# A change to a kernel

A Trainium2 kernel in raw Bass. Each change is traced through the code before it is run; then its result is given, and at the end why.

## The inputs

From the reference program:

~~~python
kernel_name = 'mk_vit_tower_d2_tok_img256_r4_f50cce'
~~~

The reference program's inputs, by name, type and shape:

~~~text
x: float32 [16, 3, 128, 128]
L0_tok_conv_w: float32 [64, 3, 16, 16]
L0_tok_conv_b: float32 [64]
L0_tok_ln_w: float32 [64]
L0_tok_ln_b: float32 [64]
L0_tok_qkv_w: float32 [192, 64]
L0_tok_qkv_b: float32 [192]
L0_tok_proj_w: float32 [64, 64]
L0_tok_proj_b: float32 [64]
L0_tok_ff_w1: float32 [256, 64]
L0_tok_ff_b1: float32 [256]
L0_tok_ff_w2: float32 [64, 256]
L0_tok_ff_b2: float32 [64]
L0_attn_ln_gamma: float32 [64]
L0_attn_ln_beta: float32 [64]
L0_attn_Wq: float32 [64, 64]
L0_attn_bq: float32 [64]
L0_attn_Wk: float32 [64, 64]
L0_attn_bk: float32 [64]
L0_attn_Wv: float32 [64, 64]
L0_attn_bv: float32 [64]
L0_attn_Wpos: float32 [64, 64]
L0_attn_u_bias: float32 [4, 16]
L0_attn_v_bias: float32 [4, 16]
L0_attn_Wout: float32 [64, 64]
L0_attn_bout: float32 [64]
L0_ffn_gate_w: float32 [64, 16]
L0_ffn_gate_b: float32 [16]
L0_ffn_w1: float32 [16, 64, 128]
L0_ffn_b1: float32 [16, 128]
L0_ffn_w2: float32 [16, 128, 64]
L0_ffn_b2: float32 [16, 64]
L0_ffn_gamma: float32 [64]
L0_ffn_beta: float32 [64]
L1_attn_w_qkv: float32 [192, 64]
L1_attn_w_proj: float32 [64, 64]
L1_attn_qn_w: float32 [2]
L1_attn_kn_w: float32 [2]
L1_ffn_ln1_w: float32 [64]
L1_ffn_ln2_w: float32 [64]
L1_ffn_wq: float32 [64, 64]
L1_ffn_wk: float32 [32, 64]
L1_ffn_wv: float32 [32, 64]
L1_ffn_wo: float32 [64, 64]
L1_ffn_router_w: float32 [8, 64]
L1_ffn_w1: float32 [8, 170, 64]
L1_ffn_w2: float32 [8, 64, 170]
L1_ffn_w3: float32 [8, 170, 64]
~~~

## The kernel

This version passes the check below. Parts that the changes do not touch are left out, as marked.

~~~python
from contextlib import ExitStack
import numpy as np
import concourse.bass as bass
from concourse import mybir
F32 = mybir.dt.float32
BF16 = mybir.dt.bfloat16
F32R = mybir.dt.float32r
U16 = mybir.dt.uint16
U32 = mybir.dt.uint32
ALU = mybir.AluOpType
ACT = mybir.ActivationFunctionType
AX = mybir.AxisListType
B, C, IMG, PATCH = 16, 3, 128, 16
D = 64
S = (IMG // PATCH) ** 2
NB = B // 2
NT = NB * S
NQ = NT // 128
KC = C * PATCH * PATCH // 128
FF = 256
E0, F0 = 16, 128
E1, F1 = 8, 170
H1ROWS = E1 * F1
# ... lines 24 to 31 stand in the diff
    "third": [("gate", 2 * E0), ("gate_b", E0), ("iota", E0), ("b2", 128), ("b1", E0), ("gamma", D), ("beta", D),
              ("wqk2", 256), ("wv2", 2 * D), ("wp2", 128), ("maskr", 8), ("maskg", 4), ("cols2", 4),
              ("wq3", 128), ("wqs3", 128), ("wk3", 128), ("wks3", 128), ("wv3", 2 * D), ("wo3", 128),
              ("rope_c", S), ("rope_s", S), ("router", 2 * E1)],
    "half": [("identb", 128), ("causal", 512), ("eye3", 2 * E0), ("sel1", 2 * H1ROWS)],
}
COL0 = ["conv_b", "ln_w", "ln_b", "ff_b1a", "ff_b1b", "ff_b2"]
COL1 = ["bq0", "bk0", "bv0", "bp0", "gamma1", "beta1", "bq1", "bk1", "bv1", "u1", "v1"]
# ... lines 40 to 46 stand in the diff
        sems = {}
        def sem(name):
            if name not in sems:
                sems[name] = ctx.enter_context(nc.semaphore(name))
            return sems[name]
        P = [ctx.enter_context(nc.psum_tensor(f"bank{i}", [128, 512], F32)) for i in range(8)]
        pos_scratch = nc.dram_tensor("pos_scratch", [2, NB // 2, 8, (S + 1) * S], F32, kind="Internal").ap()
        xt = sb("xt", [128, KC, 2 * NT])
        pk = {n: sb(f"pack_{n}", [128, width(n)], U16 if n == "half" else F32) for n in PACKS}
        w = {}
        for n, items in PACKS.items():
            at = 0
            for name, cols in items:
                w[name] = pk[n][:, at:at + cols].bitcast(BF16) if n == "half" else pk[n][:, at:at + cols]
                at += cols
        col = {}
        for base, names in (("cols0", COL0), ("cols1", COL1), ("cols2", COL2)):
            for i, name in enumerate(names):
                col[name] = w[base][:, i:i + 1]
        ident = w["ident"]
# ... lines 67 to 75 left out
            return sb(name, [128, NT])
        conv_t, xn0, h0_t, a0_t, h1_t, h2_t = (big(n) for n in ("conv_t", "xn0", "h0_t", "a0_t", "h1_t", "h2_t"))
        centred, xn = big("centred"), big("xn")
        hid = [sb(f"hid{i}", [128, NT]) for i in range(4)]
        pe_b = sb("pe_b", [128, S])
        stats = sb("stats", [128, 8, 6])
        mv = sb("mv", [128, 8, 2])
# ... lines 83 to 89 stand in the diff
        R = [sb(f"R{i}", [128, 512]) for i in range(2)]
        L = [qv_bd[:, 4 * i:4 * i + 4, :] for i in range(2)]
        cen_s = [sb(f"cen_s{i}", [128, 512]) for i in range(2)]
        prob = [sb(f"prob{i}", [128, 512]) for i in range(2)]
        prob_t = [sb(f"prob_t{i}", [128, 512]) for i in range(2)]
        rowmax = [sb(f"rowmax{i}", [128, 8]) for i in range(2)]
        rowsum = [sb(f"rowsum{i}", [128, 32]) for i in range(2)]
# ... lines 97 to 104 left out
        p_pos = sb("p_pos", [128, 4, S])
        pos_all = sb("pos_all", [128, 4, 8, S + 1])
        shifted_all = sb("shifted_all", [128, 4, 8, S])
# ... lines 108 to 123 left out
        gates3 = sb("gates3", [128, NQ, 128], BF16)
# ... lines 125 to 159 left out
        attn1 = Attn(4, 1.0 / 8.0, V4, w["mask4"],
                     dict(q=4, k_psum=2, k=1, v_psum=1, v=2, keys=4, context=4, context_t=4, context_sb=1), shift=True)
        attn2 = Attn(8, 1.0 / np.sqrt(2.0), V32, w["maskr"],
                     dict(q=2, k=1, v_psum=1, v=4, context=NB, context_t=NB, context_sb=1), units=4 * NB)
        attn3 = Attn(4, 1.0 / 4.0, V4, w["mask4"],
                     dict(q=2, k=1, v_psum=1, v=2, keys=4, context=4, context_t=4, context_sb=1), causal=True)
        N32 = 4 * NB
# ... lines 167 to 173 stand in the diff
                     "egap", "gates", "gates3", "gates_turned", "gates3_turned", "gates_sb",
                     "up0", "gate_b0", "relu0", "hid0", "moe0_out", "z", "z_turned", "h4",
                     "xb_n", "xb_turned", "xb", "qk_psum", "sq", "ms", "root", "qk_n", "qk_turned",
                     "ops2", "ot", "ots", "on", "h5_psum", "h5", "xc_n", "xc_turned", "xc", "x_n",
                     "rope_psum", "rope_q", "x2_psum", "x2", "fin", "f_n", "f_turned", "f",
                     "gate1_psum", "shift1", "exp1", "gates1", "gates31", "gates1_turned", "gates1_sb",
                     "a1", "b1", "g1", "silu1", "hid1", "moe1_out", "o_sb", "o_turned", "out_ready"):
            sem(name)
        for n in range(2):
            for what in ("up", "gelu", "down"):
                sem(f"ffn{n}_{what}")
        s_x = [sem(f"patches{k}") for k in range(KC)]
        s_pos_out = [sem(f"pos_out{i}") for i in range(4)]
        s_pos_in = [sem(f"pos_in{i}") for i in range(4)]
        block = ctx.enter_context(nc.Block())
        @block.sync
        def _(sp):
# ... lines 191 to 196 stand in the diff
            sp.dma_start(w2_sb[:], moe0_w2).then_inc(sems["moe0_down"], 16)
            sp.dma_start(d1_sb[:], moe1_w2).then_inc(sems["moe1_down"], 16)
            sp.wait_ge(sems["conv"], 1)
            for h in range(2):
                sp.dma_start(raw0[64 * h:64 * h + 64, :], moe0_w1).then_inc(sems["moe0"], 16)
            for h in range(2):
                sp.dma_start(raw1[64 * h:64 * h + 64, 0:H1ROWS], moe1_w1).then_inc(sems["moe1"], 16)
                sp.dma_start(raw1[64 * h:64 * h + 64, H1ROWS:2 * H1ROWS], moe1_w3).then_inc(sems["moe1"], 16)
            for u in range(4):
                sp.wait_ge(sems["pos_sb"], u + 1)
                for h in range(2):
                    sp.dma_start(pos_scratch[h, u].rearrange("g (i t) -> i g t", t=S + 1),
                                 pos_sb[u][64 * h:64 * h + 64]).then_inc(s_pos_out[u], 16)
            for u in range(4):
                sp.wait_ge(s_pos_out[u], 32)
                for h in range(2):
                    sp.dma_start(shifted[u][64 * h:64 * h + 64],
                                 pos_scratch[h, u][:, S:].rearrange("g (i t) -> i g t", t=S)
                                 ).then_inc(s_pos_in[u], 16)
            sp.wait_ge(sems["out_ready"], 1)
            sp.dma_start(out, out_n[:]).then_inc(sems["out"], 16)
            sp.wait_ge(sems["out"], 16)
        @block.tensor
        def _(pe):
            mm = nc.tensor.matmul
            def turn(dst, src):
                for q in range(NQ):
                    last = nc.tensor.transpose(dst[:, 128 * q:128 * q + 128], src[:, 128 * q:128 * q + 128], ident)
                return last
            def ffn(n, src):
                banks = [P[i] for i in (2, 3, 4, 5)]
                for f in range(2):
                    for h in range(2):
                        lhs = w["up_lo" if h == 0 else "up_hi"][:, 128 * f:128 * f + 128]
                        mm(banks[2 * f + h][:], lhs, src[:], start=True, stop=True).then_inc(sems[f"ffn{n}_up"], 1)
                for f in range(2):
                    for h in range(2):
                        pe.wait_ge(sems[f"ffn{n}_gelu"], 2 * f + h + 1)
                        last = mm(P[7][64 * h:64 * h + 64, :], w["down"][:, D * f:D * f + D], hid[2 * f + h][:],
                                  start=(f == 0), stop=(f == 1))
                last.then_inc(sems[f"ffn{n}_down"], 1)
            def values(a, src, wv):
                for b in range(NB):
                    for o in range(2):
                        last = mm(P[7][64 * o:64 * o + 64, D * b:D * b + D], src[:, S * b:S * b + S],
                                  wv[:, D * o:D * o + D], start=True, stop=True)
                last.then_inc(a.s("v_psum"), 1)
            def context_t(a, u, images):
                a.wait(pe, "context", u + 1)
                for n, b in enumerate(images):
                    for h in range(2):
                        last = mm(P[6][64 * h:64 * h + 64, S * b:S * b + S], ctx_n[u % 2][:, D * n:D * n + D],
                                  ident[:, 64 * h:64 * h + 64], start=True, stop=True)
                last.then_inc(a.s("context_t"), 1)
            def turn_probs(a, u):
# ... lines 252 to 254 left out
                for x in range(4):
                    last = nc.tensor.transpose(P[2 + u % 2][:, 128 * x:128 * x + 128],
                                               prob[u % 2][:, 128 * x:128 * x + 128], ident)
                last.then_inc(a.s("turned"), 1)
            def attention(a):
                wide = 2 * (a.hd + 1)
                for step in range(a.units + 4):
                    u = step
                    if u < a.units:
# ... lines 264 to 268 left out
                        cols = 512 // a.per
                        for n in range(a.per):
                            if a.causal:
                                mm(P[u % 2][:, cols * n:cols * n + cols], identb, w["causal"][:, 0:cols],
                                   start=True, stop=False)
                            last = mm(P[u % 2][:, cols * n:cols * n + cols], q_bd[:, a.per * u + n, :],
                                      R[u % 2][:, cols * n:cols * n + cols], start=not a.causal, stop=True)
# ... lines 276 to 301 left out
            pe.wait_ge(sems["second"], 16)
            mm(P[6][:, 0:S], w["wpos"][0:64, :], w["pe_s"][0:64, :], start=True, stop=True).then_inc(sems["setup_pos"], 1)
            pe.wait_ge(sems["first"], 16)
            for k in range(KC):
                pe.wait_ge(s_x[k], 16)
                for h in range(2):
                    last = mm(P[0][64 * h:64 * h + 64, :], w["conv_w"][:, D * k:D * k + D],
                              xt[:, k, NT * h:NT * h + NT], start=(k == 0), stop=(k == KC - 1))
            last.then_inc(sems["conv"], 1)
            pe.wait_ge(sems["conv_t"], 1)
            turn(P[1], conv_t).then_inc(sems["conv_n"], 1)
# ... lines 313 to 318 stand in the diff
            mm(P[4][:], w["wq0"], a0_t[:], start=True, stop=True).then_inc(attn0.s("k_psum"), 1)
            mm(P[5][:], w["wk0"], a0_t[:], start=True, stop=True).then_inc(attn0.s("k_psum"), 1)
            values(attn0, a0_t, w["wv0"])
            attention(attn0)
            attn0.wait(pe, "context_sb", 2)
            mm(P[0][:], w["wp0"], ctx_t[:], start=True, stop=True).then_inc(sems["h1_psum"], 1)
            pe.wait_ge(sems["h1"], 1)
            ffn(1, h1_t)
# ... lines 327 to 360 left out
            for q in range(NQ):
                last = nc.tensor.transpose(P[6][0:32, 128 * q:128 * q + 128],
                                           gates[:, 2 * q:2 * q + 2, :].rearrange("p a b -> p (a b)"), ident)
# ... lines 364 to 405 left out
            for o in range(2):
                for q in range(NQ):
                    last = nc.tensor.transpose(P[4 + o][:, 128 * q:128 * q + 128], qk_n[:, q, o, :], ident)
                last.then_inc(sems["qk_turned"], 1)
            a = attn2
            for step in range(N32 + 7):
# ... lines 412 to 437 left out
                if 0 <= u < N32 and u % 4 == 3:
# ... lines 439 to 442 left out
                    for g in range(4):
                        last = nc.tensor.transpose(P[7][:, 128 * g:128 * g + 128],
                                                   out_ts[b % 2][:, 128 * g:128 * g + 128], ident)
# ... lines 446 to 499 left out
            pe.wait_ge(sems["o_sb"], 1)
            turn(P[0], o_t).then_inc(sems["o_turned"], 1)
        @block.scalar
        def _(act):
            ac = nc.scalar.activation
            def gelu(n):
                for i in range(4):
# ... lines 507 to 512 stand in the diff
                   ACT.Copy).then_inc(a.s("v"), 1)
            def attention(a, units):
                for step in range(units + 1):
                    u = step
                    if u < units:
                        a.wait(act, "centred", u + 1)
                        if u >= 2:
                            a.wait(act, "turned", u - 1)
                        ac(prob[u % 2][:], cen_s[u % 2][:], ACT.Exp, scale=a.scale).then_inc(a.s("probs"), 1)
                    u = step - 1
                    if 0 <= u < units:
# ... lines 524 to 526 left out
                        ac(prob_t[u % 2][:], P[2 + u % 2][:], ACT.Copy).then_inc(a.s("probs_t"), 1)
                        if units == N32 and u % 4 == 1 and u > 4:
                            gather(u // 4 - 1)
                if units == N32:
                    gather(NB - 1)
            def gather(b):
                attn2.wait(act, "mixed", 4 * b + 4)
# ... lines 534 to 543 stand in the diff
            ac(k_t[:], P[5][:], ACT.Identity, bias=col["bk0"]).then_inc(attn0.s("k"), 1)
            ac(q_bd[0:64, :, 0:64], heads(P[4][0:64, :], NB), ACT.Identity,
# ... lines 546 to 556 stand in the diff
            attn1.wait(act, "k_psum", 1)
            ac(qv_bd[0:64, :, 0:64], heads(P[4][0:64, :], NB), ACT.Identity,
               bias=bqv[0:64]).then_inc(attn1.s("q"), 1)
            ac(q_bd[0:64, :, 0:64], heads(P[4][0:64, :], NB), ACT.Identity,
               bias=bqu[0:64]).then_inc(attn1.s("q"), 1)
            attn1.wait(act, "k_psum", 2)
            ac(k_t[:], P[5][:], ACT.Identity, bias=col["bk1"]).then_inc(attn1.s("k"), 1)
            even_values(attn1)
            for u in range(4):
# ... lines 566 to 574 stand in the diff
            ac(egap[:], gap[:], ACT.Exp).then_inc(sems["egap"], 1)
            act.wait_ge(sems["gates_turned"], 1)
            ac(gates_t[:], P[6][0:32, :], ACT.Copy).then_inc(sems["gates_sb"], 1)
            UB = [P[0], P[1], P[5], P[6]]
            for i in range(2 * E0):
                act.wait_ge(sems["up0"], i + 1)
                if i >= 2:
# ... lines 582 to 587 stand in the diff
            for n in range(2):
                act.wait_ge(sems["qk_psum"], n + 1)
                ac(sq[:, 512 * n:512 * n + 512], P[2 + n][:], ACT.Square).then_inc(sems["sq"], 1)
            attn2.wait(act, "v_psum", 1)
            v_in = P[7][:].rearrange("p (b h g d) -> p b h g d", b=NB, h=2, d=2)
            v_out = V32.rearrange("p (b g) c -> p b g c", b=NB)
            for h in range(2):
# ... lines 595 to 618 stand in the diff
                if i >= 2:
                    act.wait_ge(sems["hid1"], i - 1)
                ac(relu_h[i % 2][0:rows, :], P[i % 2][0:rows, :], ACT.Silu).then_inc(sems["silu1"], 1)
            act.wait_ge(sems["moe1_out"], 1)
            ac(o_t[:], P[4][:], ACT.Copy).then_inc(sems["o_sb"], 1)
        @block.vector
        def _(dve):
            v = nc.vector
            steps = [0]
            def link(ins):
                steps[0] += 1
                ins.then_inc(sems["dve_step"], 1)
                dve.wait_ge(sems["dve_step"], steps[0])
            def link_all(ins):
                steps[0] += 1
                ins.then_inc(sems["dve_step"], 1)
            def moments(src):
                for g in range(8):
                    link_all(v.bn_stats(stats[:, g, :], src[:, D * g:D * g + D]))
                dve.wait_ge(sems["dve_step"], steps[0])
# ... lines 639 to 648 stand in the diff
                return v.tensor_tensor(heads(dst, 8), heads(centred[:], 8), over(r, D), ALU.mult)
            EPS = 1e-5
            def double_norm(src, dst, done, eps2):
                moments(src)
# ... lines 653 to 659 stand in the diff
                v.tensor_copy(a.V[64:128, :, a.hd + 1:2 * a.hd + 1],
                              P[7][64:128, :].rearrange("p (a b) -> p a b", b=a.hd)).then_inc(a.s("v"), 1)
            def centre_scores(a, u):
                a.wait(dve, "scores", u + 1)
                if u >= 2:
                    a.wait(dve, "probs", u - 1)
                src = P[u % 2][:]
                if a.shift:
                    dve.wait_ge(s_pos_in[u], 32)
                    src = cen_s[u % 2][:]
                    link(v.tensor_tensor(src, P[u % 2][:], shifted[u].rearrange("p g t -> p (g t)"), ALU.add))
                link(v.tensor_reduce(rowmax[u % 2][:], heads(src, 8), AX.X, ALU.max))
                v.tensor_tensor(heads(cen_s[u % 2][:], 8), heads(src, 8), over(rowmax[u % 2][:], S),
                                ALU.subtract).then_inc(a.s("centred"), 1)
            def normalise(a, u):
# ... lines 675 to 678 left out
                link(v.reciprocal(rowsum[u % 2][:, 0:8], o[:, :, a.hd]))
# ... lines 680 to 687 left out
            def one_hots(n, done):
# ... lines 689 to 691 left out
                dve.wait_ge(sems["dve_step"], steps[0])
                for k in range(2):
                    link_all(v.tensor_tensor(hot[k][:, :, 0:n], hot[k][:, :, 0:n], over(w12[:, :, k], n), ALU.mult))
                dve.wait_ge(sems["dve_step"], steps[0])
# ... lines 696 to 698 left out
            def split3(n, done):
# ... lines 700 to 703 left out
                link(v.tensor_copy(part(0), g))
                link(v.tensor_tensor(r, g, part(0), ALU.subtract))
                link(v.tensor_copy(part(1), r))
                v.tensor_tensor(part(2), r, part(1), ALU.subtract).then_inc(sems[done], 1)
            def split_x(src, ready, done):
# ... lines 709 to 712 left out
                dve.wait_ge(sems["dve_step"], steps[0])
                for h in range(2):
                    p, other = slice(64 * h, 64 * h + 64), slice(64 - 64 * h, 128 - 64 * h)
                    v.tensor_tensor(x_split[h][other, :], src[p, :], x_split[h][p, :].bitcast(F32),
                                    ALU.subtract).then_inc(sems[done], 1)
            dve.wait_ge(sems["second"], 16)
            dve.wait_ge(sems["setup_pos"], 1)
            v.tensor_tensor(p_pos[:], each(P[6][:, 0:S], 4), over(w["mask4"], S), ALU.mult).then_inc(sems["p_pos"], 1)
            dve.wait_ge(sems["conv_n"], 1)
# ... lines 722 to 728 stand in the diff
            v.scalar_tensor_tensor(out=heads(h0_t[:], NB), in0=heads(P[2][:], NB), scalar=col["ln_w"],
                                   in1=each(pe_b[:], NB), op0=ALU.mult, op1=ALU.add).then_inc(sems["h0"], 1)
            dve.wait_ge(sems["ffn0_down"], 1)
            v.tensor_scalar(a0_t[:], P[7][:], col["ff_b2"], None, ALU.add).then_inc(attn0.s("context_sb"), 1)
            dve.wait_ge(sems["zeros"], 5)
            attn0.wait(dve, "k_psum", 1)
            v.tensor_scalar(q_bd[64:128, :, 64:128], heads(P[4][64:128, :], NB), col["bq0"][64:128], None,
# ... lines 736 to 752 left out
                            ALU.add).then_inc(attn1.s("q"), 1)
            odd_values(attn1)
            attention(attn1)
            dve.wait_ge(sems["h3_psum"], 1)
            dve.wait_ge(sems["h2_nb"], 1)
            v.tensor_tensor(h3_n[:], P[0][:], h2_nb[:], ALU.add).then_inc(sems["h3"], 1)
            dve.wait_ge(sems["h3"], 1)
# ... lines 760 to 766 stand in the diff
            dve.wait_ge(sems["gate_psum"], 1)
            link(v.tensor_tensor(logit[:], P[7][:, 0:8 * E0].rearrange("p (g e) -> p g e", g=8),
                                 each(w["gate_b"], 8), ALU.add))
            for g in range(8):
                link_all(v.max(top8[:, g, :], logit[:, g, :]))
            dve.wait_ge(sems["dve_step"], steps[0])
            for g in range(8):
                link_all(v.max_index(top8i[:, g, :], top8[:, g, :], logit[:, g, :]))
            v.tensor_tensor(gap[:], top8[:, :, 1], top8[:, :, 0], ALU.subtract).then_inc(sems["gap"], 1)
            dve.wait_ge(sems["dve_step"], steps[0])
            link(v.tensor_copy(topf[:], top8i[:]))
            dve.wait_ge(sems["egap"], 1)
            link(v.tensor_scalar(wsum[:], egap[:], 1.0, None, ALU.add))
# ... lines 780 to 786 stand in the diff
            for i in range(2 * E0):
                dve.wait_ge(sems["relu0"], i + 1)
                dve.wait_ge(sems["gate_b0"], i + 1)
                v.tensor_tensor(gated[i % 4][:], P[2 + i % 2][:], relu_h[i % 2][:], ALU.mult).then_inc(sems["hid0"], 1)
            dve.wait_ge(sems["moe0_out"], 1)
            v.tensor_tensor(z_t[:], P[4][:], y_t[:], ALU.add).then_inc(sems["z"], 1)
            dve.wait_ge(sems["z_turned"], 1)
# ... lines 794 to 800 stand in the diff
            v.tensor_tensor(h4_n[:], centred[:], h3_nb[:], ALU.add).then_inc(sems["h4"], 1)
            dve.wait_ge(sems["h4"], 1)
# ... lines 803 to 809 stand in the diff
                pair = sq[:, 512 * n:512 * n + 512].rearrange("p (a d) -> p a d", d=2)
                link(v.tensor_tensor(qk_ms[:, 256 * n:256 * n + 256], pair[:, :, 0], pair[:, :, 1], ALU.add))
                v.tensor_scalar(qk_ms[:, 256 * n:256 * n + 256], qk_ms[:, 256 * n:256 * n + 256], 0.5, 1e-6,
                                ALU.mult, ALU.add).then_inc(sems["ms"], 1)
            attn2.wait(dve, "v_psum", 1)
            v_in = P[7][:].rearrange("p (b h g d) -> p b h g d", b=NB, h=2, d=2)
            v_out = V32.rearrange("p (b g) c -> p b g c", b=NB)
            for h in range(2):
                v.tensor_copy(v_out[64:128, :, :, 6 * h + 3:6 * h + 5], v_in[64:128, :, h]).then_inc(attn2.s("v"), 1)
            dve.wait_ge(sems["root"], 1)
            link(v.reciprocal(qk_ms, qk_r))
# ... lines 821 to 827 left out
            def normalise32(b):
# ... lines 829 to 834 left out
                for h in range(2):
                    p = slice(64 * h, 64 * h + 64)
                    of = o[p, :, 6 * h:6 * h + 6].rearrange("p a (o d) -> p a o d", o=2)
                    link_all(v.reciprocal(rs[p], of[:, :, :, 2]))
                dve.wait_ge(sems["dve_step"], steps[0])
# ... lines 840 to 851 left out
                if 0 <= u < N32 and u % 4 == 3:
                    normalise32(u // 4)
            dve.wait_ge(sems["h5_psum"], 1)
            v.tensor_tensor(h5_n[:], P[0][:], h4_n[:], ALU.add).then_inc(sems["h5"], 1)
            dve.wait_ge(sems["h5"], 1)
            moments(h5_n)
            link(v.tensor_scalar(rin[:, 8:16], mv[:, :, 1], EPS, None, ALU.add))
# ... lines 859 to 865 stand in the diff
                dve.wait_ge(sems["rope_psum"], i + 1)
                link_all(v.tensor_tensor(heads(rope[i], NB), heads(P[bank][:], NB),
                                         each(w["rope_c" if i % 2 == 0 else "rope_s"], NB), ALU.mult))
                if i == 1:
                    dve.wait_ge(sems["dve_step"], steps[0])
                    for h in range(2):
                        p = slice(64 * h, 64 * h + 64)
                        v.tensor_tensor(q_bd[p, :, 64 * h:64 * h + 64], heads(rope[0][p, :], NB),
                                        heads(rope[1][p, :], NB), ALU.add).then_inc(attn3.s("q"), 1)
            dve.wait_ge(sems["dve_step"], steps[0])
            v.tensor_tensor(k_t[:], rope[2], rope[3], ALU.add).then_inc(attn3.s("k"), 1)
            odd_values(attn3)
            attention(attn3)
            dve.wait_ge(sems["x2_psum"], 1)
            dve.wait_ge(sems["x_n"], 1)
            v.tensor_tensor(x2_n[:], P[0][:], x_n[:], ALU.add).then_inc(sems["x2"], 1)
# ... lines 882 to 891 stand in the diff
            lg = P[7][:, 0:8 * E1].rearrange("p (g e) -> p g e", g=8)
            link(v.tensor_reduce(gap[:], lg, AX.X, ALU.max))
            v.tensor_tensor(logit[:, :, 0:E1], lg, over(gap[:], E1), ALU.subtract).then_inc(sems["shift1"], 1)
            dve.wait_ge(sems["exp1"], 1)
            link(v.tensor_reduce(wsum[:], resid[:, :, 0:E1], AX.X, ALU.add))
            link(v.reciprocal(gap[:], wsum[:]))
            link(v.tensor_tensor(logit[:, :, 0:E1], resid[:, :, 0:E1], over(gap[:], E1), ALU.mult))
            for g in range(8):
                link_all(v.max(top8[:, g, :], logit[:, g, 0:E1]))
            dve.wait_ge(sems["dve_step"], steps[0])
            for g in range(8):
                link_all(v.max_index(top8i[:, g, :], top8[:, g, :], logit[:, g, 0:E1]))
            link_all(v.tensor_tensor(wsum[:], top8[:, :, 0], top8[:, :, 1], ALU.add))
            dve.wait_ge(sems["dve_step"], steps[0])
            link_all(v.tensor_copy(topf[:], top8i[:]))
            link(v.tensor_scalar(wsum[:], wsum[:], 1e-9, None, ALU.add))
# ... lines 908 to 914 stand in the diff
            for i in range(2 * T1):
                rows = min(128, H1ROWS - 128 * (i // 2))
                dve.wait_ge(sems["silu1"], i + 1)
                dve.wait_ge(sems["b1"], i + 1)
                link(v.tensor_tensor(relu_h[i % 2][0:rows, :], P[2 + i % 2][0:rows, :], relu_h[i % 2][0:rows, :],
                                     ALU.mult))
                dve.wait_ge(sems["g1"], i + 1)
                v.tensor_tensor(gated[i % 4][0:rows, :], P[5 + i % 2][0:rows, :], relu_h[i % 2][0:rows, :],
                                ALU.mult).then_inc(sems["hid1"], 1)
            dve.wait_ge(sems["o_turned"], 1)
            dve.wait_ge(sems["fin"], 1)
            v.tensor_tensor(out_n[:], P[0][:], fin_n[:], ALU.add).then_inc(sems["out_ready"], 1)
# ... lines 927 to 938 stand in the diff
                    if u == 0:
                        a.wait(pool, "k", 1)
                    if u >= 2:
                        a.wait(pool, "scores", u - 1)
                    for n in range(a.per):
                        b = a.per * u + n
                        ins = g.tensor_tensor(
                            R[u % 2][:, 512 // a.per * n:512 // a.per * (n + 1)].rearrange("p (h j) -> p h j", j=S),
                            each(k_t[:, S * b:S * b + S], a.H), over(a.mask, S), ALU.mult)
                    ins.then_inc(a.s("keys"), 1)
            def split_weights(raw, split, loaded, n, done):
                pool.wait_ge(sems[loaded], n)
                for h in range(2):
                    p = slice(64 * h, 64 * h + 64)
                    g.tensor_copy(split[h][p, :], raw[p, :]).then_inc(sems[done], 1)
                pool.wait_ge(sems[done], 2)
                for h in range(2):
                    p = slice(64 * h, 64 * h + 64)
# ... lines 957 to 963 stand in the diff
            pool.wait_ge(sems["zeros"], 3)
            g.memset(V0[0:64, :, 8:9], 1.0).then_inc(sems["zeros"], 1)
            g.memset(V0[64:128, :, 17:18], 1.0).then_inc(sems["zeros"], 1)
# ... lines 967 to 974 stand in the diff
            pool.wait_ge(sems["ones"], 5)
            g.memset(V4[0:64, :, 16:17], 1.0).then_inc(sems["ones"], 1)
            g.memset(V4[64:128, :, 33:34], 1.0).then_inc(sems["ones"], 1)
            pool.wait_ge(sems["ones"], 7)
            keys(attn0)
            attn0.wait(pool, "keys", attn0.units)
            split_weights(raw0, w1_split, "moe0", 32, "w1_split")
# ... lines 982 to 994 stand in the diff
            g.memset(V32, 0.0).then_inc(sems["moe_zeros"], 1)
            pool.wait_ge(sems["moe_zeros"], 2)
            for h in range(2):
# ... lines 998 to 1005 stand in the diff
                if b >= 2:
                    attn2.wait(pool, "scores", 4 * (b - 1))
                g.tensor_tensor(heads(R[b % 2][:], 8), each(k_t[:, S * b:S * b + S], 8), over(w["maskr"], S),
# ... lines 1009 to 1020 stand in the diff
    out[:k, :n] = a
    out[k:, n:] = a
    return out
def rows128(a):
    out = np.zeros((128, a.shape[1]), a.dtype)
    out[:a.shape[0]] = a
    return out
# ... lines 1028 to 1037 left out
def lay_out(a):
# ... lines 1039 to 1041 left out
    patches = np.ascontiguousarray(x.transpose(1, 3, 5, 0, 2, 4)).reshape(KC, 128, 2 * NT)
    i, pos = angles(D, S)
    div = np.exp(-np.log(f(10000.0)) * i / f(D)).astype(f)
    pe = np.zeros((S, D), f)
    pe[:, 0::2], pe[:, 1::2] = np.sin(pos * div), np.cos(pos * div)
    div1 = np.exp(i * f(-np.log(10000.0) / D)).astype(f)
    pe1 = np.zeros((S, D), f)
# ... lines 1049 to 1052 left out
    def column(*cols):
        return np.stack([twice(x.reshape(-1, 1))[:, 0] if x.size == D else x.reshape(-1) for x in cols], axis=1)
    def pad(m, n):
        return np.concatenate([m, np.zeros((128, n - m.shape[1]), m.dtype)], axis=1)
    qkv = a["L0_tok_qkv_w"].T
    qkv_b = a["L0_tok_qkv_b"]
    ffup = a["L0_tok_ff_w1"].T
    zero = np.zeros((D, FF), f)
    ffb = a["L0_tok_ff_b1"]
    qn, kn = (np.tile(a[f"L1_attn_{n}n_w"], D // 2) for n in "qk")
    first = {
        "conv_w": a["L0_tok_conv_w"].reshape(D, KC, 128).transpose(2, 1, 0).reshape(128, KC * D),
        "ident": np.eye(128, dtype=f),
# ... lines 1066 to 1071 stand in the diff
    second = {
        "wq0": block_diagonal(qkv[:, :D]), "wk0": block_diagonal(qkv[:, D:2 * D]),
        "wv0": value_weights(qkv[:, 2 * D:], 8), "wp0": block_diagonal(a["L0_tok_proj_w"].T),
        "cols1": pad(column(qkv_b[:D], qkv_b[D:2 * D], qkv_b[2 * D:], a["L0_tok_proj_b"], a["L0_attn_ln_gamma"],
                            a["L0_attn_ln_beta"], a["L0_attn_bq"], a["L0_attn_bk"], a["L0_attn_bv"],
                            a["L0_attn_u_bias"].reshape(-1), a["L0_attn_v_bias"].reshape(-1)), 16),
        "mask8": mask(8, c // 8), "mask4": mask(4, c // 16),
# ... lines 1079 to 1088 left out
    fr = np.outer(np.arange(S, dtype=f), inv)
# ... lines 1090 to 1093 left out
    third = {
# ... lines 1095 to 1108 left out
    key = np.arange(512) % S
    query = np.arange(128) % S
    sel1 = np.zeros((128, 2, H1ROWS), f)
    eye3 = np.zeros((128, 2 * E0), f)
# ... lines 1113 to 1119 left out
    def packed(name, parts):
        got = [parts[n] for n, _ in PACKS[name]]
        assert [g.shape[1] for g in got] == [n for _, n in PACKS[name]], name
        return np.ascontiguousarray(np.concatenate(got, axis=1))
    def hidden(wt):
        return np.ascontiguousarray(wt.reshape(H1ROWS, D).T)
    w2 = np.zeros((T1 * 128, D), f)
# ... lines 1127 to 1133 stand in the diff
        "moe1_w1": hidden(a["L1_ffn_w1"]), "moe1_w3": hidden(a["L1_ffn_w3"]),
        "moe1_w2": np.ascontiguousarray(w2.reshape(T1, 128, D).transpose(1, 0, 2)).reshape(128, T1 * D),
    }
def kernel(**inputs):
    import concourse.bacc as bacc
    from concourse.bass_utils import run_bass_kernel_spmd
    arrays = lay_out(inputs)
# ... lines 1141 to 1144 left out
    tower_program(nc, **args, out=out)
    r = run_bass_kernel_spmd(nc, [{f"in_{n}": x for n, x in arrays.items()}], core_ids=[0])
    got = r.results[0]["out_tokens"]
    return np.ascontiguousarray(got.reshape(2, S, NQ, 2, D).transpose(3, 2, 0, 1, 4)).reshape(B, S, D)
~~~

## The check

Each version is built for the chip and then run in the instruction-level simulator with its race detector on. The run must end, and the outputs must be finite and agree with the reference within bounds. A version can fail by a data race, a semaphore race, a deadlock, NaN or inf, wrong values, a read of memory that it has not written, or a refusal by the build. The simulator fills memory that was never written with NaN and refuses most reads of bytes that still belong to an earlier tile.

## Change 1, to the kernel above

~~~diff
--- before.py
+++ after.py
@@ -24,8 +24,8 @@
 T1 = -(-H1ROWS // 128)
 NEG = -1e30
 PACKS = {
-    "first": [("conv_w", KC * D), ("ident", 128), ("cols0", 8), ("pe_t", S), ("up_lo", FF), ("up_hi", FF),
-              ("down", 2 * D)],
+    "first": [("conv_w", KC * D), ("ident", 128), ("cols0", 8), ("pe_t", S)],
+    "ffn": [("up_lo", FF), ("up_hi", FF), ("down", 2 * D)],
     "second": [("wq0", 128), ("wk0", 128), ("wv0", 2 * D), ("wp0", 128), ("cols1", 16), ("mask8", 8),
                ("mask4", 4), ("wpos", 128), ("pe_s", S), ("wq1", 128), ("wk1", 128), ("wv1", 2 * D),
                ("wo1", 128), ("bout", D)],
@@ -40,7 +40,7 @@
 COL2 = ["qn", "kn", "ln1", "ln2"]
 def width(pack):
     return sum(n for _, n in PACKS[pack])
-def tower_program(nc, patches, first, second, third, half_consts, moe0_w1, moe0_w2, moe1_w1, moe1_w3, moe1_w2, out):
+def tower_program(nc, patches, first, ffn_w, second, third, half_consts, moe0_w1, moe0_w2, moe1_w1, moe1_w3, moe1_w2, out):
     with ExitStack() as ctx:
         def sb(name, shape, dt=F32):
             return ctx.enter_context(nc.sbuf_tensor(name, shape, dt))
@@ -83,7 +83,9 @@
         rin = sb("rin", [128, 16])
         rout = sb("rout", [128, 16])
         msq = sb("msq", [128, 8])
-        minus_half = sb("minus_half", [128, 16])
+        root_sb = sb("root_sb", [128, 16])
+        one = sb("one", [128, 1])
+        scrap = sb("scrap", [128, 24])
         q_bd = sb("q_bd", [128, NB, 128])
         qv_bd = sb("qv_bd", [128, NB, 128])
         k_t = big("k_t")
@@ -167,7 +169,7 @@
         for name in ("conv", "conv_t", "conv_n", "n0", "xn0_turned", "h0", "pe_b", "setup_pos", "p_pos", "bias1",
                      "zeros", "ones", "moe_zeros", "w1_split", "u_split", "moe0_down", "moe1_down", "x0_high", "x0_split", "x1_high",
                      "x1_split", "half_m",
-                     "dve_step", "act_step", "pool_step", "rin", "rout", "first", "second", "third", "halfw",
+                     "dve_step", "act_step", "pool_step", "rin", "rout", "one", "first", "ffn_w", "second", "third", "halfw",
                      "moe0", "moe1", "out",
                      "h1_psum", "h1", "h2", "h2_turned", "h2_n", "h2_nb", "xa_n", "xa_turned", "xa",
                      "pos_psum", "pos_sb", "h3_psum", "h3", "h3_nb", "y_n", "y_turned", "y", "gate_psum", "gap",
@@ -191,6 +193,7 @@
             sp.dma_start(pk["first"][:], first).then_inc(sems["first"], 16)
             for k in range(KC):
                 sp.dma_start(xt[:, k, :], patches[k]).then_inc(s_x[k], 16)
+            sp.dma_start(pk["ffn"][:], ffn_w).then_inc(sems["ffn_w"], 16)
             sp.dma_start(pk["second"][:], second).then_inc(sems["second"], 16)
             sp.dma_start(pk["third"][:], third).then_inc(sems["third"], 16)
             sp.dma_start(pk["half"][:], half_consts).then_inc(sems["halfw"], 16)
@@ -313,6 +316,7 @@
             pe.wait_ge(sems["n0"], 1)
             turn(P[2], xn0).then_inc(sems["xn0_turned"], 1)
             pe.wait_ge(sems["h0"], 1)
+            pe.wait_ge(sems["ffn_w"], 16)
             ffn(0, h0_t)
             pe.wait_ge(sems["ffn0_down"], 1)
             attn0.wait(pe, "context_sb", 1)
@@ -507,6 +511,16 @@
                     act.wait_ge(sems[f"ffn{n}_up"], i + 1)
                     ac(hid[i][:], P[2 + i][:], ACT.Gelu_apprx_tanh,
                        bias=col["ff_b1a" if i < 2 else "ff_b1b"]).then_inc(sems[f"ffn{n}_gelu"], 1)
+            roots, loads = [0], [0]
+            def load_table(function):
+                loads[0] += 1
+                ac(scrap[:, loads[0]:loads[0] + 1], one[:], function)
+            def root(cols=8, then=None):
+                roots[0] += 1
+                act.wait_ge(sems["rin"], roots[0])
+                ac(root_sb[:, 0:cols], rin[:, 0:cols], ACT.Sqrt).then_inc(sems["rout"], 1)
+                if then is not None:
+                    load_table(then)
             def even_values(a):
                 a.wait(act, "v_psum", 1)
                 ac(a.V[0:64, :, 0:a.hd], P[7][0:64, :].rearrange("p (a b) -> p a b", b=a.hd),
@@ -534,10 +548,14 @@
                 if b >= 2:
                     act.wait_ge(sems["on"], b - 1)
                 ac(out_ts[b % 2][:], P[4 + b % 2][:], ACT.Copy).then_inc(sems["ots"], 1)
+            act.wait_ge(sems["one"], 1)
+            load_table(ACT.Sqrt)
             act.wait_ge(sems["first"], 16)
             act.wait_ge(sems["conv"], 1)
             ac(conv_t[:], P[0][:], ACT.Identity, bias=col["conv_b"]).then_inc(sems["conv_t"], 1)
+            root(then=ACT.Gelu_apprx_tanh)
             gelu(0)
+            load_table(ACT.Exp)
             act.wait_ge(sems["second"], 16)
             act.wait_ge(sems["zeros"], 5)
             attn0.wait(act, "k_psum", 2)
@@ -546,11 +564,14 @@
                bias=col["bq0"][0:64]).then_inc(attn0.s("q"), 1)
             even_values(attn0)
             attention(attn0, attn0.units)
+            load_table(ACT.Gelu_apprx_tanh)
             attn0.wait(act, "context_t", attn0.units)
             ac(ctx_t[:], P[6][:], ACT.Identity, bias=col["bv0"]).then_inc(attn0.s("context_sb"), 1)
             gelu(1)
+            load_table(ACT.Sqrt)
             act.wait_ge(sems["h2_turned"], 1)
             ac(h2_n[:], P[0][:], ACT.Copy).then_inc(sems["h2_n"], 1)
+            root(then=ACT.Exp)
             act.wait_ge(sems["xa_turned"], 1)
             ac(xa_t[:], P[1][:], ACT.Identity, bias=col["beta1"], scale=col["gamma1"]).then_inc(sems["xa"], 1)
             act.wait_ge(sems["bias1"], 2)
@@ -566,9 +587,11 @@
                 act.wait_ge(sems["pos_psum"], u + 1)
                 ac(pos_sb[u][:, :, 1:S + 1], heads(P[2 + u % 2][:], 8), ACT.Copy).then_inc(sems["pos_sb"], 1)
             attention(attn1, attn1.units)
+            load_table(ACT.Sqrt)
             attn1.wait(act, "context_t", attn1.units)
             ac(ctx_t[:], P[6][:], ACT.Identity, bias=col["bv1"]).then_inc(attn1.s("context_sb"), 1)
             act.wait_ge(sems["third"], 16)
+            root(then=ACT.Exp)
             act.wait_ge(sems["y_turned"], 1)
             ac(y_t[:], P[1][:], ACT.Copy).then_inc(sems["y"], 1)
             act.wait_ge(sems["gap"], 1)
@@ -582,6 +605,9 @@
                     act.wait_ge(sems["hid0"], i - 1)
                 ac(relu_h[i % 2][:], UB[i % 4][:], ACT.Relu,
                    bias=w["b1"][:, i // 2:i // 2 + 1]).then_inc(sems["relu0"], 1)
+            load_table(ACT.Sqrt)
+            root()
+            root()
             act.wait_ge(sems["moe_zeros"], 6)
             act.wait_ge(sems["xb_turned"], 1)
             ac(xb_t[:], P[1][:], ACT.Copy).then_inc(sems["xb"], 1)
@@ -595,24 +621,30 @@
                 ac(v_out[0:64, :, :, 6 * h:6 * h + 2], v_in[0:64, :, h], ACT.Copy).then_inc(attn2.s("v"), 1)
             act.wait_ge(sems["ms"], 2)
             ac(qk_r, qk_ms, ACT.Sqrt).then_inc(sems["root"], 1)
+            load_table(ACT.Exp)
             act.wait_ge(sems["qk_turned"], 1)
             ac(q_bd[0:64, :, 0:64], heads(P[4][0:64, :], NB), ACT.Copy,
                scale=col["qn"][0:64]).then_inc(attn2.s("q"), 1)
             act.wait_ge(sems["qk_turned"], 2)
             ac(k_t[:], P[5][:], ACT.Copy, scale=col["kn"]).then_inc(attn2.s("k"), 1)
             attention(attn2, N32)
+            load_table(ACT.Sqrt)
             attn2.wait(act, "context_t", NB)
             ac(ctx_t[:], P[6][:], ACT.Copy).then_inc(attn2.s("context_sb"), 1)
+            root(16, then=ACT.Exp)
             act.wait_ge(sems["xc_turned"], 1)
             ac(xc_t[:], P[1][:], ACT.Copy, scale=col["ln1"]).then_inc(sems["xc"], 1)
             even_values(attn3)
             attention(attn3, attn3.units)
+            load_table(ACT.Sqrt)
             attn3.wait(act, "context_t", attn3.units)
             ac(ctx_t[:], P[6][:], ACT.Copy).then_inc(attn3.s("context_sb"), 1)
+            root(then=ACT.Exp)
             act.wait_ge(sems["f_turned"], 1)
             ac(f_t[:], P[1][:], ACT.Copy, scale=col["ln2"]).then_inc(sems["f"], 1)
             act.wait_ge(sems["shift1"], 1)
             ac(resid[:, :, 0:E1], logit[:, :, 0:E1], ACT.Exp).then_inc(sems["exp1"], 1)
+            load_table(ACT.Silu)
             for i in range(2 * T1):
                 rows = min(128, H1ROWS - 128 * (i // 2))
                 act.wait_ge(sems["a1"], i + 1)
@@ -639,10 +671,11 @@
                 for g in range(8):
                     link_all(v.bn_aggr(mv[:, g, :], stats[:, g, :]))
                 dve.wait_ge(sems["dve_step"], steps[0])
-            powers = [0]
-            def root(n):
-                powers[0] += 1
-                dve.wait_ge(sems["rout"], powers[0])
+            roots = [0]
+            def root(cols=8):
+                roots[0] += 1
+                dve.wait_ge(sems["rout"], roots[0])
+                link(v.reciprocal(rout[:, 0:cols], root_sb[:, 0:cols]))
             def centre(src):
                 link(v.tensor_tensor(heads(centred[:], 8), heads(src, 8), over(mv[:, :, 0], D), ALU.subtract))
             def scaled(dst, r):
@@ -653,7 +686,7 @@
                 v.tensor_scalar(rin[:, 0:8], mv[:, :, 1], 1.0 + eps2, EPS * eps2, ALU.mult,
                                 ALU.add).then_inc(sems["rin"], 1)
                 centre(src)
-                root(1)
+                root()
                 scaled(dst, rout[:, 0:8]).then_inc(done, 1)
             def odd_values(a):
                 a.wait(dve, "v_psum", 1)
@@ -722,7 +755,7 @@
             moments(P[1])
             v.tensor_scalar(rin[:, 0:8], mv[:, :, 1], EPS, None, ALU.add).then_inc(sems["rin"], 1)
             centre(P[1][:])
-            root(1)
+            root()
             scaled(xn0[:], rout[:, 0:8]).then_inc(sems["n0"], 1)
             dve.wait_ge(sems["xn0_turned"], 1)
             dve.wait_ge(sems["pe_b"], 1)
@@ -760,7 +793,7 @@
             moments(h3_n)
             v.tensor_scalar(rin[:, 0:8], mv[:, :, 1], EPS, None, ALU.add).then_inc(sems["rin"], 1)
             centre(h3_n[:])
-            root(1)
+            root()
             scaled(y_n[:], rout[:, 0:8]).then_inc(sems["y_n"], 1)
             split_x(y_t, "y", "x0_split")
             dve.wait_ge(sems["third"], 16)
@@ -780,7 +813,7 @@
             link(v.reciprocal(w12[:, :, 0], wsum[:]))
             link(v.tensor_tensor(w12[:, :, 1], w12[:, :, 0], egap[:], ALU.mult))
             one_hots(E0, "gates")
-            dve.wait_ge(sems["zeros"], 5)
+            dve.wait_ge(sems["moe_zeros"], 1)
             split3(E0, "gates3")
             dve.wait_ge(sems["gates3_turned"], 1)
             v.tensor_copy(gates_t3[:], P[5][:].bitcast(BF16)[:, 0:NT]).then_inc(sems["gates_sb"], 1)
@@ -794,7 +827,7 @@
             moments(P[0])
             v.tensor_scalar(rin[:, 0:8], mv[:, :, 1], EPS, None, ALU.add).then_inc(sems["rin"], 1)
             centre(P[0][:])
-            root(1)
+            root()
             link(scaled(xn[:], rout[:, 0:8]))
             link(v.tensor_tensor(heads(centred[:], 8), heads(xn[:], 8), each(w["gamma"], 8), ALU.mult))
             dve.wait_ge(sems["h3_nb"], 1)
@@ -803,7 +836,7 @@
             moments(h4_n)
             v.tensor_scalar(rin[:, 0:8], mv[:, :, 1], EPS, None, ALU.add).then_inc(sems["rin"], 1)
             centre(h4_n[:])
-            root(1)
+            root()
             scaled(xn[:], rout[:, 0:8]).then_inc(sems["xb_n"], 1)
             for n in range(2):
                 dve.wait_ge(sems["sq"], n + 1)
@@ -859,7 +892,7 @@
             v.tensor_scalar(rin[:, 0:8], mv[:, :, 1], 1.0 + 1e-6, EPS * 1e-6, ALU.mult,
                             ALU.add).then_inc(sems["rin"], 1)
             centre(h5_n[:])
-            root(1)
+            root(16)
             scaled(xn[:], rout[:, 0:8]).then_inc(sems["xc_n"], 1)
             scaled(x_n[:], rout[:, 8:16]).then_inc(sems["x_n"], 1)
             for i, bank in enumerate((4, 5, 2, 3)):
@@ -882,10 +915,9 @@
             dve.wait_ge(sems["x2"], 1)
             moments(x2_n)
             link(v.tensor_tensor(msq[:], mv[:, :, 0], mv[:, :, 0], ALU.mult))
-            link(v.scalar_tensor_tensor(out=rin[:, 0:8], in0=mv[:, :, 1], scalar=1e-6, in1=msq[:], op0=ALU.add,
-                                        op1=ALU.add))
-            v.tensor_copy(rin[:, 8:16], rin[:, 0:8]).then_inc(sems["rin"], 1)
-            root(1)
+            v.scalar_tensor_tensor(out=rin[:, 0:8], in0=mv[:, :, 1], scalar=1e-6, in1=msq[:], op0=ALU.add,
+                                   op1=ALU.add).then_inc(sems["rin"], 1)
+            root()
             v.tensor_tensor(heads(xn[:], 8), heads(x2_n[:], 8), over(rout[:, 0:8], D), ALU.mult).then_inc(sems["f_n"], 1)
             split_x(f_t, "f", "x1_split")
             dve.wait_ge(sems["gate1_psum"], 1)
@@ -908,7 +940,7 @@
             link(v.reciprocal(gap[:], wsum[:]))
             link(v.tensor_tensor(w12[:], top8[:, :, 0:2], over(gap[:], 2), ALU.mult))
             one_hots(E1, "gates1")
-            dve.wait_ge(sems["half_m"], 2)
+            dve.wait_ge(sems["half_m"], 1)
             split3(E1, "gates31")
             dve.wait_ge(sems["gates1_turned"], 1)
             v.tensor_copy(gates_t3[:], P[7][:].bitcast(BF16)[:, 0:NT]).then_inc(sems["gates1_sb"], 1)
@@ -927,12 +959,6 @@
         @block.gpsimd
         def _(pool):
             g = nc.gpsimd
-            n_pow = [0]
-            def power(cols):
-                n_pow[0] += 1
-                pool.wait_ge(sems["rin"], n_pow[0])
-                g.tensor_tensor(rout[:, 0:cols], rin[:, 0:cols], minus_half[:, 0:cols],
-                                ALU.pow).then_inc(sems["rout"], 1)
             def keys(a):
                 cols = S * a.per
                 for u in range(a.units):
@@ -957,7 +983,7 @@
                     g.tensor_tensor(split[1 - h][p, :], raw[p, :], split[h][p, :].bitcast(F32),
                                     ALU.subtract).then_inc(sems[done], 1)
                 pool.wait_ge(sems[done], 4)
-            g.memset(minus_half[:], -0.5).then_inc(sems["half_m"], 1)
+            g.memset(one[:], 1.0).then_inc(sems["one"], 1)
             g.memset(q_bd[:], 0.0).then_inc(sems["zeros"], 1)
             g.memset(V0[:], 0.0).then_inc(sems["zeros"], 1)
             g.memset(qv_bd[:], 0.0).then_inc(sems["zeros"], 1)
@@ -967,8 +993,6 @@
             pool.wait_ge(sems["zeros"], 5)
             pool.wait_ge(sems["first"], 16)
             g.tensor_scalar(pe_b[:], w["pe_t"], col["ln_b"], None, ALU.add).then_inc(sems["pe_b"], 1)
-            pool.wait_ge(sems["half_m"], 1)
-            power(8)
             g.memset(V4[:], 0.0).then_inc(sems["ones"], 1)
             for i in range(4):
                 g.memset(pos_sb[i], 0.0).then_inc(sems["ones"], 1)
@@ -982,13 +1006,12 @@
             pool.wait_ge(sems["second"], 16)
             g.tensor_tensor(bqv[:], col["bq1"], col["v1"], ALU.add).then_inc(sems["bias1"], 1)
             g.tensor_tensor(bqu[:], col["bq1"], col["u1"], ALU.add).then_inc(sems["bias1"], 1)
-            power(8)
             pool.wait_ge(sems["h2_n"], 1)
             g.tensor_tensor(heads(h2_nb[:], 8), heads(h2_n[:], 8), each(w["bout"], 8), ALU.add).then_inc(sems["h2_nb"], 1)
             keys(attn1)
             g.memset(gates3[:], 0.0).then_inc(sems["moe_zeros"], 1)
-            power(8)
             pool.wait_ge(sems["third"], 16)
+            pool.wait_ge(sems["h3"], 1)
             g.tensor_tensor(heads(h3_nb[:], 8), heads(h3_n[:], 8), each(w["beta"], 8), ALU.add).then_inc(sems["h3_nb"], 1)
             pool.wait_ge(sems["h3_nb"], 1)
             split_weights(raw1, u_split, "moe1", 64, "u_split")
@@ -998,8 +1021,6 @@
                 g.memset(V32[0:64, :, 6 * h + 2:6 * h + 3], 1.0).then_inc(sems["moe_zeros"], 1)
                 g.memset(V32[64:128, :, 6 * h + 5:6 * h + 6], 1.0).then_inc(sems["moe_zeros"], 1)
             pool.wait_ge(sems["moe_zeros"], 6)
-            power(8)
-            power(8)
             attn2.wait(pool, "k", 1)
             attn2.wait(pool, "q", 2)
             for b in range(NB):
@@ -1009,12 +1030,10 @@
                                 ALU.mult).then_inc(sems["ops2"], 1)
                 g.tensor_tensor(L[b % 2], each(q_bd[:, b, :], 4), over(w["maskg"], 128),
                                 ALU.mult).then_inc(sems["ops2"], 1)
-            power(16)
             keys(attn3)
             pool.wait_ge(sems["x2"], 1)
             g.tensor_tensor(fin_n[:], x2_n[:], h5_n[:], ALU.add).then_inc(sems["fin"], 1)
             g.memset(gates3[:], 0.0).then_inc(sems["half_m"], 1)
-            power(16)
 def block_diagonal(a):
     k, n = a.shape
     out = np.zeros((2 * k, 2 * n), a.dtype)
@@ -1066,6 +1085,8 @@
         "cols0": pad(column(a["L0_tok_conv_b"], a["L0_tok_ln_w"], a["L0_tok_ln_b"], ffb[:128], ffb[128:],
                             a["L0_tok_ff_b2"]), 8),
         "pe_t": twice(pe.T),
+    }
+    ffn_w = {
         "up_lo": np.concatenate([ffup, zero]), "up_hi": np.concatenate([zero, ffup]),
         "down": a["L0_tok_ff_w2"].T.reshape(2, 128, D).transpose(1, 0, 2).reshape(128, 2 * D),
     }
@@ -1127,7 +1148,7 @@
     w2[:H1ROWS] = a["L1_ffn_w2"].transpose(0, 2, 1).reshape(H1ROWS, D)
     return {
         "patches": patches,
-        "first": packed("first", first), "second": packed("second", second), "third": packed("third", third),
+        "first": packed("first", first), "ffn_w": packed("ffn", ffn_w), "second": packed("second", second), "third": packed("third", third),
         "half_consts": np.ascontiguousarray(packed("half", half).view(np.uint16)[:, 1::2]),
         "moe0_w1": np.ascontiguousarray(a["L0_ffn_w1"].transpose(1, 0, 2)).reshape(D, E0 * F0),
         "moe0_w2": np.ascontiguousarray(a["L0_ffn_w2"].transpose(1, 0, 2)).reshape(F0, E0 * D),
~~~

### Trace

1. The hunks in order.
- PACKS: `up_lo`, `up_hi`, `down` leave `first` for a new pack `ffn`.
- Signature: gains `ffn_w`.
- SBUF: `minus_half` [128,16] goes; `root_sb` [128,16], `one` [128,1], `scrap` [128,24] arrive.
- Semaphores: `one` and `ffn_w` are added.
- sync: a DMA of `pk["ffn"]` after the patches.
- tensor: a wait on `ffn_w` before `ffn(0, h0_t)`.
- scalar: `load_table`, `root`, 7 root calls, table loads.
- vector: `root(cols)` waits `rout` and adds a reciprocal; the `rin` copy for x2 goes; two gates3 waits change.
- gpsimd: all `power` calls and the `half_m` wait go; memset of `one`; a new wait on `h3`.
- host: dict `ffn_w` and its packing.

2. Pack widths. `ffn` is 256 + 256 + 128 = 640 columns, exactly what `first` loses. The host gives `up_lo` as ffup [64,256] over zero [64,256], which is [128,256], and `down` as [128,128], so the assertion in `packed` holds. The dict key `"ffn_w"` matches the parameter; how `args` is formed is left out. The declared SBUF data grows by 25 fp32 columns, 100 bytes of data per partition; the total cannot be formed.

3. Who orders the ffn weights? PE has `pe.wait_ge(sems["ffn_w"], 16)` before `ffn(0, h0_t)`. One DMA of 16 feeds that semaphore, so 16 means landed. `ffn(1, ...)` is later on PE. The biases `ff_b1a`, `ff_b2` stay in `cols0` of `first`, for which ACT still waits.

4. Scrap indices. Table loads run: Sqrt 1, Gelu 2, Exp 3, Gelu 4, Sqrt 5, Exp 6, Sqrt 7, Exp 8, Sqrt 9, Exp 10, Sqrt 11, Exp 12, Sqrt 13, Exp 14, Silu 15. The last writes `scrap[:, 15:16]`, inside 24, each column once. `one` is read after `act.wait_ge(sems["one"], 1)`, met only by its memset. The operands are plain SBUF [128,1], legal for ScalarE.

5. Do the root counts agree? DVE calls: conv norm 1, double_norm 2, h3 3, z 4, h4 5, h5 6 (16 columns), x2 7. ACT: conv 1, after h2_n 2, after attn1 3, two after the relu loop 4 and 5, `root(16)` 6, after attn3 7. Widths match; x2 now fills and uses only 0:8. The double_norm call itself is in left-out lines, but the removed `power` list also had seven entries.

6. Handshake. DVE writes `rin`, inc `rin`; ACT waits n, writes `root_sb`, inc `rout`; DVE waits n, then `link(v.reciprocal(rout..., root_sb...))`. Can ACT overwrite `root_sb` early? Its next write needs `rin` n+1, which DVE issues only after that link's wait. Can DVE overwrite `rin` early? It has waited `rout` n, raised when ACT finished reading. For x2 the formerly linked `rin` write now carries the increment itself, and its `msq` input is linked. At h5, `rin[:, 8:16]` is linked before the incrementing write of 0:8.

7. Deadlock on ACT's in-order stream? Root 1 follows conv_t; DVE needs `conv_n`, which PE gives from conv_t. Root 3 follows `context_sb` of attn1, from which h3_psum comes; h3 also needs `h2_nb`, which Pool makes from `h2_n`, issued by ACT earlier. Roots 4 and 5 follow all relu0 increments; z needs moe0_out and h4 needs `h3_nb` from Pool, which waits on `third` and `h3`. Root 6 follows `context_sb` of attn2, root 7 that of attn3. Root 2 follows h2_n, and the xa norm has no printed need of a later ACT result. No cycle in the printed lines.

8. Which orders did Pool's `rout` supply to DVE? First, gates3: the memset increments `moe_zeros` first of all, and DVE now waits `moe_zeros` 1 before split3. Could a V32 memset meet that count instead? It comes later in the same Pool queue, after waits on `h3`, on `h3_nb` (an increment by a later Pool instruction) and on the u_split increments, so the first increment is the gates3 one. The second memset is now the only increment of `half_m`, and DVE waits 1: 2 minus the removed minus_half increment.

9. V32: the old `power` 4 and 5 followed `pool.wait_ge(sems["moe_zeros"], 6)`, so DVE's V32 copies were covered through `rout`. Now ACT's roots 4 and 5 come before `act.wait_ge(sems["moe_zeros"], 6)`. Are DVE's writes to `v_out[64:128...]` uncovered? DVE first waits `sq` 1 and 2, and ACT raises `sq` after the moe_zeros wait. The chain is Pool memsets, ACT, `sq`, DVE. Ordered.

10. V4 and `pos_sb`: old `rout` 2 came after `ones` 7. DVE's odd_values(attn1) writes V4. Pool waits `ones` 7 before `keys(attn0)`; PE's attn0 scores consume R, and DVE's `a.wait(dve, "scores", u + 1)` for attn0 precedes attn1. PE's wait on keys is in left-out lines, but R is its operand. ACT's writes to V4 and pos_sb come after `bias1` 2, which follows `ones` 7 on Pool.

11. `bqu`, `bqv` for DVE's attn1 queries: Pool writes them with `bias1`, and old `rout` 2 came behind them. ACT waits `bias1` 2. DVE's lead-up is left out, so whether it waits `bias1` itself is unseen; no printed line shows it missing.

12. Which orders did Pool lose by not waiting on `rin`? `h3_nb` reads `h3_n`: the new `pool.wait_ge(sems["h3"], 1)` covers it. `h2_nb` waits `h2_n`. `ops2` waits attn2's k and q. keys(attn3) waits attn3's k before touching R, and that k is written after all attn2 work. `fin_n` waits x2, after which DVE no longer reads layer 0's gates3. The earlier V4 memset touches a buffer whose declaration is left out; nothing printed places it over `xt`.

13. Arithmetic: 1/sqrt(rin) replaces rin to the power -0.5, with variance plus a positive epsilon. The Trainium skill's ScalarE page advises exactly a Sqrt and VectorE's reciprocal in place of Rsqrt. Sqrt's loose table budget still measured tens of ULP, far from a wrong value.

14. Weighing: every printed dependency lost with `power` has a replacement. The riskiest access is DVE's copy into V32, closed by `dve.wait_ge(sems["sq"], n + 1)` behind ACT's moe_zeros wait. The remaining doubt is a data race on the bias columns or on a hidden alias. The forecast is a pass.

Verdict before the run: it passes the check (chance of passing: 83 in 100).

### Result

The version passed the check.

## Why change 1 passed

A near version failed with a data race:

~~~text
RaceCondition: Single-core race (core 0)
WRITE(gates3) without proper synchronization with prior op WRITE(gates3) which is Pool instruction #43, but this WRITE is only synchronized with Pool instructions through #42.
Prior Instruction I-3277 :  PL Memset out=[dt.bfloat16@gates3_set:[[512, 128], [1, 512]]] mode=Const constant=0  update:S[moe_zeros]++1
Current Instruction I-2516 : DVE TensorCopy wait:S[zeros]>=5 out=[dt.bfloat16@gates3_set:[[512, 128], [128, 4], [1, 32]]] in=[dt.float32@gates_set:[[128, 128], [1, 128]]]  update:S[dve_step]++1
~~~

From that version to this one:

~~~diff
--- before.py
+++ after.py
@@ -814,5 +814,5 @@
             link(v.tensor_tensor(w12[:, :, 1], w12[:, :, 0], egap[:], ALU.mult))
             one_hots(E0, "gates")
-            dve.wait_ge(sems["zeros"], 5)
+            dve.wait_ge(sems["moe_zeros"], 1)
             split3(E0, "gates3")
             dve.wait_ge(sems["gates3_turned"], 1)
~~~

The easiest place to break is `gates3`. Pool clears it with `g.memset(gates3[:], 0.0).then_inc(sems["moe_zeros"], 1)`, and DVE then writes it in `split3(E0, "gates3")`.

In the starting kernel DVE waited `zeros` 5 there, a count met by the early memsets and saying nothing of this one. The real protection was Pool's third `power(8)`, which stood after the memset. DVE's `root(1)` waited for its `rout` increment, so that wait covered the memset as well. The change moves the `rout` increments to ACT, and the cover goes.

The near version kept `zeros` 5. Its message names the pair: Pool Memset I-3277, instruction #43, against DVE TensorCopy I-2516 with `wait:S[zeros]>=5`, synchronized with Pool only through #42.

This version differs from it in one line, `dve.wait_ge(sems["moe_zeros"], 1)`. The count is the right one: the V32 memset, next to increment `moe_zeros`, follows later on Pool behind the `h3` and `h3_nb` waits. The deciding rule, from the message and the code, is that a write on one engine needs a wait which covers the other engine's earlier write to the same bytes. The second `gates3` memset is now the only increment of `half_m`, and DVE waits 1.

On a chip. No chip run of this version is shown, and a pass in the simulator leaves that open.

The trace in hindsight. The forecast was right. Step 8 decided it: it asked which orders Pool's `rout` had supplied, took `gates3` first, and showed that the first `moe_zeros` increment can only be its memset. Step 14 put the V32 copy first as the riskiest access; the near run failed at `gates3` instead.

Step 13 is false in "advises exactly a Sqrt and VectorE's reciprocal": the ScalarE page gives the reciprocal followed by a Sqrt, while this code takes Sqrt first. The value is the same up to rounding.

Steps 5, 10 and 11 rested partly on left-out lines (the `double_norm` call, PE's wait on keys, DVE's wait before `bqu` and `bqv`), and step 12 on V4's unseen declaration. The pass settles those doubts for the checker only.

To carry over. When work that incremented a semaphore moves to another engine, list every earlier access of the old engine that the waits on it also covered, and find for each a wait that covers it. A wait left standing beside the reader may be met by older increments and cover nothing.
